# A change to a kernel

A Trainium2 kernel in Tile for eight cores. Each change is traced through the code before it is run; then its result is given, and at the end why.

## The inputs

From the reference program:

~~~python
kernel_name = 'mk_hybrid_d1_jaxref_r8_6f90a3'
~~~

The reference program's inputs, by name, type and shape, before any split over the cores:

~~~text
L0_attn_a_x: bfloat16 [4, 1024, 128]
L0_attn_a_w_attn: bfloat16 [256, 128]
L0_attn_a_b_attn: bfloat16 [256]
L0_attn_a_w_k2: bfloat16 [128, 128]
L0_attn_a_b_k2: bfloat16 [128]
L0_attn_a_w_proj: bfloat16 [128, 128]
L0_attn_a_b_proj: bfloat16 [128]
L0_attn_b_W_in: bfloat16 [128, 512]
L0_attn_b_conv_w: bfloat16 [256, 1, 4]
L0_attn_b_conv_b: bfloat16 [256]
L0_attn_b_W_x: bfloat16 [256, 96]
L0_attn_b_W_dt: bfloat16 [64, 256]
L0_attn_b_b_dt: bfloat16 [256]
L0_attn_b_A_log: bfloat16 [256, 16]
L0_attn_b_D: bfloat16 [256]
L0_attn_b_W_out: bfloat16 [256, 128]
L0_ffn_sw1: bfloat16 [128, 256]
L0_ffn_sw2: bfloat16 [128, 256]
L0_ffn_sw3: bfloat16 [256, 128]
L0_ffn_ew1: bfloat16 [8, 128, 256]
L0_ffn_ew2: bfloat16 [8, 128, 256]
L0_ffn_ew3: bfloat16 [8, 256, 128]
L0_ffn_rw: bfloat16 [128, 8]
L0_ffn_rb: bfloat16 [8]
~~~

## The kernel

This version passes the check below.

~~~python
import contextlib
import numpy as np
from concourse import mybir, bass
from concourse.libnrt import PhysicalAddress
from concourse.kernels.custom_comms.operand import DstId, remote_transfer
from concourse.kernels.custom_comms.subchip_allgather import plan
A = mybir.ActivationFunctionType
O = mybir.AluOpType
BF, HF, F32, U32 = mybir.dt.bfloat16, mybir.dt.float16, mybir.dt.float32, mybir.dt.uint32
T, D = 1024, 128
LS = [256, 512, 256]
NCH = len(LS)
ST = [sum(LS[:c]) for c in range(NCH)]
SC = 8.0 ** -0.5
def input_shard_spec():
    return {
        "L0_attn_a_x": (("core_a", "core_b"), None, None),
        "L0_attn_a_w_k2": ("hbm", None),
        "L0_attn_a_b_k2": ("hbm",),
        "L0_attn_b_W_dt": (None, "hbm"),
        "L0_attn_b_b_dt": ("hbm",),
        "L0_attn_b_A_log": ("hbm", None),
        "L0_attn_b_D": ("hbm",),
    }
class K:
    pass
def kernel(tc, ins, outs):
    nc = tc.nc
    V, S, G, PE = nc.vector, nc.scalar, nc.gpsimd, nc.tensor
    i_ = lambda n: ins["L0_" + n]
    k = K()
    with contextlib.ExitStack() as st:
        P = st.enter_context(tc.sbuf_pool(name="sb", bufs=1))
        PS = st.enter_context(tc.psum_pool(name="ps", bufs=1))
        DR = st.enter_context(tc.tile_pool(name="dr", bufs=1, space=bass.MemoryType.DRAM))
        def sb(name, shape, dt=HF, bufs=1):
            return P.tile(shape, dt, tag=name, name=name, bufs=bufs)
        def pt_(tag, bufs, shape=None, dt=F32):
            return PS.tile(shape or [128, 512], dt, tag=tag, name=tag, bufs=bufs)
        def pv():
            return pt_("pv", 1)
        def ab(dt=F32):
            return pt_("ab", 6, [128, 512] if dt == F32 else [128, 1024], dt)
        def acc():
            return pt_("acc", 1)
        def exp_table():
            if k.table != "exp":
                S.preload_act_table_set("natural_log_exp_and_others")
                k.table = "exp"
        def silu_table():
            if k.table != "silu":
                S.preload_act_table_set("silu_and_others")
                k.table = "silu"
        k.table = "exp0"
        yfull = [sb(f"yfull{c}", [128, 2, 2, LS[c] // 2]) for c in range(NCH)]
        xm = [sb(f"xm{c}", [128, 4 + LS[c]]) for c in range(NCH)]
        yrec = [sb(f"yrec{c}", [128, 2, LS[c] // 2]) for c in range(NCH)]
        every = [sb(f"every{c}", [128, 8, LS[c] // 256 * D], BF) for c in range(NCH)]
        cc = st.enter_context(tc.collective(
            replica_groups=[list(range(8))],
            shared_outs=[t[:] for t in yfull + xm + yrec + every], sems=4 * NCH))
        def send(slot, src_of, dst_of):
            for arm in tc.SwitchCoreId([mybir.EngineType.Pool], n=128):
                me = plan(2, 0)[arm.pa.phys]
                tr = []
                for d, w in enumerate(me.writes):
                    pa = PhysicalAddress.from_phys(w.dst)
                    tr.append(remote_transfer(
                        dst_ids=[DstId(rid=pa.rid, pnc=pa.pnc)], dma_engine_mask=w.engines,
                        remote_sem=cc.sems[slot].sem, src=src_of(d), dst=dst_of(me.rank)))
                cc.remote_dma_fused(tr)
        pid = nc.sync.partition_id()
        r = pid % 2
        nr = 1 - r
        pida = nc.scalar.partition_id()
        ra = pida % 2
        S.preload_act_table_set("exp_and_others")
        ii = np.arange(128)
        table = np.zeros((128, 384), np.float32)
        tsm = np.zeros((128, 18), np.float32)
        table[:, 0:128] = np.eye(128)
        blk = (ii[:, None] // 32 == ii[None] // 32) & (ii[:, None] % 32 < 8) & (ii[None] % 32 < 8)
        table[:, 128:256] = blk
        table[:, 256:384] = ii[:, None] < ii[None]
        tsm[:, 0:8] = np.arange(8)[None]
        tsm[8::32, 8] = 1.0
        tsm[0:64, 10:18] = ii[:64, None] // 8 == ii[None, :8]
        tabh = np.zeros((128, 128 + 256), np.float16)
        tabh[:, 0:128] = np.eye(128)
        for f in range(64):
            tabh[f, 128 + (f // 32) * 128 + 32 * ((f // 8) % 4) + f % 8] = 1.0
        vs = np.zeros((256, 64), np.float16)
        for c in range(2):
            for f in range(64):
                vs[c * 128 + 64 * c + f, f] = 1.0
        pat = np.zeros((2, 2048), np.float16)
        pat[0, 8::32] = 1.0
        tabd = nc.inline_tensor(table, name="tabd")
        tsmd = nc.inline_tensor(tsm, name="tsmd")
        tabhd = nc.inline_tensor(tabh, name="tabhd")
        vsd = nc.inline_tensor(vs, name="vsd")
        patd = nc.inline_tensor(pat, name="patd")
        xt = sb("xt", [128, 8, D], BF)
        xv = i_("attn_a_x")[0, :, :].rearrange("(n p) d -> p n d", p=128)
        nc.sync.dma_start(out=xt[:, 0:2, :], in_=xv[:, 0:2, :])
        th = sb("th", [128, 384])
        nc.scalar.dma_start(out=th[:], in_=tabhd[:, :])
        wnat = sb("wnat", [64, 3, D], BF)
        wa = i_("attn_a_w_attn").rearrange("(m h p) d -> p m h d", m=2, h=2)
        nc.scalar.dma_start(out=wnat[:, 2, :], in_=i_("attn_a_w_k2")[:, :])
        nc.sync.dma_start(out=wnat[:, 0:2, :].unsqueeze(2), in_=wa[:, :, bass.ds(r, 1), :])
        bnat = sb("bnat", [64, 3], BF)
        ba = i_("attn_a_b_attn").rearrange("(m h p) -> p m h", m=2, h=2)
        nc.sync.dma_start(out=bnat[:, 0:2].unsqueeze(2), in_=ba[:, :, bass.ds(r, 1)])
        nc.scalar.dma_start(out=bnat[:, 2:3], in_=i_("attn_a_b_k2").rearrange("(a b) -> a b", b=1)[:, :])
        tsmall = sb("tsmall", [128, 18], F32)
        nc.scalar.dma_start(out=tsmall[:], in_=tsmd[:, :])
        nc.sync.dma_start(out=xt[:, 2:6, :], in_=xv[:, 2:6, :])
        vsel = sb("vsel", [128, 64])
        nc.scalar.dma_start(out=vsel[:], in_=vsd[bass.ds(ra * 128, 128), :])
        nc.sync.dma_start(out=xt[:, 6:8, :], in_=xv[:, 6:8, :])
        vaug = sb("vaug", [128, 8, 8, 32])
        yar = sb("yar", [128, 8, 8, 32])
        eau = sb("eau", [128, 8, 8, 32])
        nc.sync.dma_start(out=vaug[:].rearrange("p a b c -> p (a b c)"), in_=patd[0:1, :].to_broadcast([128, 2048]))
        tab = sb("tab", [128, 384], F32)
        nc.sync.dma_start(out=tab[:], in_=tabd[:, :])
        nc.sync.dma_start(out=yar[:].rearrange("p a b c -> p (a b c)"), in_=patd[1:2, :].to_broadcast([128, 2048]))
        nc.sync.dma_start(out=eau[:].rearrange("p a b c -> p (a b c)"), in_=patd[1:2, :].to_broadcast([128, 2048]))
        xo = [sb(f"xo{c}", [128, LS[c] // 256, D], BF) for c in range(NCH)]
        for c in range(NCH):
            nc.sync.dma_start(out=xo[c][:], in_=i_("attn_a_x")[0, bass.ds(r * (LS[c] // 2) + ST[c], LS[c] // 2), :].rearrange("(n p) d -> p n d", p=128))
        wpn = sb("wpn", [128, D], BF)
        nc.sync.dma_start(out=wpn[:], in_=i_("attn_a_w_proj")[:, :])
        bpr = sb("bpr", [1, D], BF)
        nc.sync.dma_start(out=bpr[:], in_=i_("attn_a_b_proj").rearrange("(a b) -> a b", a=1)[:, :])
        w1 = sb("w1", [128, 9, 256], BF)
        w2 = sb("w2", [128, 9, 256], BF)
        w3 = sb("w3", [128, 9, 2, D], BF)
        rw = sb("rw", [128, 8], BF)
        rb = sb("rb", [1, 8], BF)
        nc.sync.dma_start(out=rw[:], in_=i_("ffn_rw")[:, :])
        nc.sync.dma_start(out=rb[:], in_=i_("ffn_rb").rearrange("(a b) -> a b", a=1)[:, :])
        nc.sync.dma_start(out=w1[:, 8, :], in_=i_("ffn_sw1")[:, :])
        nc.sync.dma_start(out=w2[:, 8, :], in_=i_("ffn_sw2")[:, :])
        nc.sync.dma_start(out=w3[:, 8], in_=i_("ffn_sw3")[:, :].rearrange("(a p) d -> p a d", p=128))
        nc.sync.dma_start(out=w1[:, 0:8, :], in_=i_("ffn_ew1")[:, :, :].rearrange("e p h -> p e h"))
        nc.sync.dma_start(out=w2[:, 0:8, :], in_=i_("ffn_ew2")[:, :, :].rearrange("e p h -> p e h"))
        for a in range(2):
            nc.sync.dma_start(out=w3[:, 0:8, a, :], in_=i_("ffn_ew3")[:, a * 128:(a + 1) * 128, :].rearrange("e p d -> p e d"))
        winx = sb("winx", [128, 2, D], BF)
        winz = sb("winz", [128, D], BF)
        cwb = sb("cwb", [128, 2, D, 4], BF)
        cb = sb("cb", [128, 2], BF)
        wx = sb("wx", [128, 2, 96], BF)
        wdt = sb("wdt", [64, D], BF)
        bdt = sb("bdt", [1, D], BF)
        alog = sb("alog", [128, 16], BF)
        dcol = sb("dcol", [128, 1], BF)
        wo = sb("wo", [128, 2, D], BF)
        win = i_("attn_b_W_in")
        cw = i_("attn_b_conv_w")[:, :, :].rearrange("c a k -> a c k")
        cbd = i_("attn_b_conv_b").rearrange("(a b) -> a b", b=1)
        for o, rr in enumerate((r, nr)):
            nc.sync.dma_start(out=winx[:, o, :], in_=win[:, bass.ds(rr * 128, 128)])
            nc.sync.dma_start(out=cwb[:, o], in_=cw[:, bass.ds(rr * 128, 128), :].to_broadcast([128, 128, 4]))
            nc.sync.dma_start(out=cb[:, o:o + 1], in_=cbd[bass.ds(rr * 128, 128), :])
            nc.sync.dma_start(out=wx[:, o, :], in_=i_("attn_b_W_x")[bass.ds(rr * 128, 128), :])
        nc.sync.dma_start(out=winz[:], in_=win[:, bass.ds(r * 128 + 256, 128)])
        nc.sync.dma_start(out=wdt[:], in_=i_("attn_b_W_dt")[:, :])
        nc.sync.dma_start(out=bdt[:], in_=i_("attn_b_b_dt").rearrange("(a b) -> a b", a=1)[:, :])
        nc.sync.dma_start(out=alog[:], in_=i_("attn_b_A_log")[:, :])
        nc.sync.dma_start(out=dcol[:], in_=i_("attn_b_D").rearrange("(a b) -> a b", b=1)[:, :])
        nc.sync.dma_start(out=wo[:], in_=i_("attn_b_W_out")[:, :].rearrange("(a p) d -> p a d", p=128))
        idf = tab[:, 0:128]
        blockm = tab[:, 128:256]
        strict = tab[:, 256:384]
        iota8 = tsmall[:, 0:8]
        row8 = tsmall[:, 8:9]
        headsel = tsmall[0:64, 10:18]
        idh = th[:, 0:128]
        sel = th[0:64, 128:384]
        idb = sb("idb", [128, 128], BF)
        ones = sb("ones", [1, 512])
        G.memset(ones[:], 1.0)
        epsc = sb("epsc", [128, 1], F32)
        G.memset(epsc[:], 1e-5)
        nhalf = sb("nhalf", [128, 8], F32)
        G.memset(nhalf[:], -0.5)
        def rstd(mv, ve, n, act=False):
            if act:
                exp_table()
                S.activation(ve[:, 0:n], mv[:, 0:n, 1], A.Ln, bias=epsc[:])
                S.activation(ve[:, 0:n], ve[:, 0:n], A.Exp, scale=-0.5)
                return
            V.tensor_scalar(ve[:, 0:n], mv[:, 0:n, 1], 1e-5, None, op0=O.add)
            G.tensor_tensor(ve[:, 0:n], ve[:, 0:n], nhalf[:, 0:n], op=O.pow)
        wpad = sb("wpad", [128, 3, 256], BF)
        selb = sb("selb", [64, 256], BF)
        def weights():
            V.tensor_copy(selb[:], sel)
            k.wps = ab(), ab()
            for m in range(3):
                PE.matmul(k.wps[m // 2][:, (m % 2) * 256:(m % 2) * 256 + 256], lhsT=wnat[:, m, :], rhs=selb[:], start=True, stop=True)
        def weights2():
            V.tensor_copy(wpad[:, 0:2, :].rearrange("p a b -> p (a b)"), k.wps[0][:])
            S.copy(wpad[:, 2, :], k.wps[1][:, 0:256])
        bcol = sb("bcol", [128, 2, 3], F32)
        bt = sb("bt", [128, 2], F32)
        def biases():
            ps = ab()
            for g in range(2):
                PE.matmul(ps[:, 3 * g:3 * g + 3], lhsT=selb[:, g * 128:(g + 1) * 128], rhs=bnat[:], start=(g == 0), stop=(g == 1))
            V.tensor_copy(bcol[:], ps[:, 0:6].rearrange("p (g m) -> p g m", g=2))
            V.tensor_scalar(bcol[:, :, 1], bcol[:, :, 1], row8, None, op0=O.add)
            V.tensor_scalar(bt[:], bcol[:, :, 2], 0.01 * SC, None, op0=O.mult)
        sq = sb("sq", [64, 2, D], F32)
        nr_ = sb("nr_", [64, 2], F32)
        half = sb("half", [64, 2], F32)
        G.memset(half[:], 0.5)
        def bound1():
            V.tensor_tensor(sq[:], wnat[:, 0:2, :], wnat[:, 0:2, :], op=O.mult)
            V.tensor_reduce(nr_[:], sq[:], axis=mybir.AxisListType.X, op=O.add)
            G.tensor_tensor(nr_[:], nr_[:], half[:], op=O.pow)
        def bound2():
            ba_ = sb("ba_", [64, 2], F32)
            pr_ = sb("pr_", [64, 1], F32)
            V.scalar_tensor_tensor(ba_[:], bnat[:, 0:2], -1.0, bnat[:, 0:2], op0=O.mult, op1=O.max)
            V.scalar_tensor_tensor(nr_[:], nr_[:], 11.32, ba_[:], op0=O.mult, op1=O.add)
            V.tensor_tensor(pr_[:], nr_[:, 0:1], nr_[:, 1:2], op=O.mult)
            k.pr = pr_
        def bound3():
            pr_ = k.pr
            mb = sb("mb", [1, 1], F32)
            fl = sb("fl", [1, 1], mybir.dt.int32)
            ps = ab()
            PE.matmul(ps[0:1, 0:8], lhsT=pr_[:], rhs=headsel, start=True, stop=True)
            V.tensor_reduce(mb[:], ps[0:1, 0:8], axis=mybir.AxisListType.X, op=O.max)
            V.tensor_scalar(fl[:], mb[:], 60.0 / SC, None, op0=O.is_gt)
            k.fl = fl
        def flag():
            k.flag = nc.values_load(k.fl[0:1, 0:1], engines=(mybir.EngineType.PE, mybir.EngineType.DVE), min_val=0, max_val=1)
        def true_max(cs):
            with tc.If(k.flag > 0):
                nm = sb("nm", [128, 8, 32], HF)
                mrow = sb("mrow", [128, 8, 2], F32)
                ps, pt = ab(), ab(HF)
                V.memset(nm[:], 0.0)
                for t in range(ST[cs[0]] // 128, (ST[cs[-1]] + LS[cs[-1]]) // 128):
                    ts = slice(t * 128, t * 128 + 128)
                    w = (t + 1) * 128
                    for h in range(8):
                        g, j = h // 4, h % 4
                        rows = slice(32 * j, 32 * j + 8)
                        for i, o in enumerate(range(0, w, 512)):
                            n = min(512, w - o)
                            PE.matmul(ps[:, 0:n], lhsT=qT[rows, g, ts], rhs=kT[rows, g, o:o + n], start=True, stop=True, tile_position=(32 * j, 0))
                            if o + n == w:
                                V.scalar_tensor_tensor(ps[:, n - 128:n], strict, -1e30, ps[:, n - 128:n], op0=O.mult, op1=O.add)
                            V.tensor_reduce(mrow[:, h, i:i + 1], ps[:, 0:n], axis=mybir.AxisListType.X, op=O.max)
                    if w > 512:
                        V.tensor_tensor(mrow[:, :, 0], mrow[:, :, 0], mrow[:, :, 1], op=O.max)
                    V.tensor_scalar(nm[:, :, 8], mrow[:, :, 0], -1.0, None, op0=O.mult)
                    for g in range(2):
                        PE.transpose(pt[:, g * 128:(g + 1) * 128], nm[:, 4 * g:4 * g + 4, :].rearrange("p j i -> p (j i)"), idh)
                    V.tensor_tensor(qT[:, :, ts], qT[:, :, ts], pt[:, 0:256].rearrange("p (g t) -> p g t", g=2), op=O.add)
        xn = sb("xn", [128, 8, D])
        xnT = sb("xnT", [128, T + 1])
        qT = sb("qT", [128, 2, T])
        kT = sb("kT", [128, 2, T])
        qaT = sb("qaT", [128, 2, T])
        kaT = sb("kaT", [128, 2, T])
        katok = sb("katok", [128, 8, 256])
        vsh = sb("vsh", [128, 8, 64])
        k.S = None
        xst = sb("xst", [128, 8, 6], F32)
        xmv = sb("xmv", [128, 8, 2], F32)
        xve = sb("xve", [128, 8], F32)
        def xstats(lo, hi):
            a, b = lo // 128, hi // 128
            for t in range(a, b):
                V.bn_stats(xst[:, t, :], xt[:, t, :])
            for t in range(a, b):
                V.bn_aggr(xmv[:, t, :], xst[:, t, :])
        def xrstd(lo, hi):
            a, b = lo // 128, hi // 128
            rstd(xmv[:, a:b], xve[:, a:b], b - a)
        def xapply(lo, hi):
            a, n = lo // 128, (hi - lo) // 128
            ps = ab(HF)
            for t in range(a, a + n):
                V.tensor_scalar(xn[:, t, :], xt[:, t, :], xmv[:, t, 0:1], xve[:, t:t + 1], op0=O.subtract, op1=O.mult)
            for t in range(n):
                PE.transpose(ps[:, t * 128:(t + 1) * 128], xn[:, a + t, :], idh)
            V.tensor_copy(xnT[:, lo:hi], ps[:, 0:hi - lo])
        def qk(lo, hi):
            w = hi - lo
            for g in range(2):
                gs = slice(g * 128, g * 128 + 128)
                p1 = ab()
                PE.matmul(p1[:, 0:w], lhsT=wpad[:, 0, gs], rhs=xnT[:, lo:hi], start=True, stop=True)
                V.tensor_scalar(qT[:, g, lo:hi], p1[:, 0:w], bcol[:, g, 0:1], None, op0=O.add)
                p1 = ab()
                PE.matmul(p1[:, 0:w], lhsT=wpad[:, 1, gs], rhs=xnT[:, lo:hi], start=True, stop=True)
                S.activation(kT[:, g, lo:hi], p1[:, 0:w], A.Identity, bias=bcol[:, g, 1:2])
        def vproj(lo, hi):
            ps = ab()
            a, n = lo // 128, (hi - lo) // 128
            for t in range(n):
                PE.matmul(ps[:, t * 64:(t + 1) * 64], lhsT=xnT[:, lo + t * 128:lo + t * 128 + 128], rhs=vsel[:], start=(t == 0), stop=(t == n - 1))
            V.tensor_copy(vaug[:, a:a + n, :, 0:8], ps[:, 0:n * 64].rearrange("p (t h i) -> p t h i", t=n, h=8))
        def qaka(lo, hi):
            w = hi - lo
            for g in range(2):
                gs = slice(g * 128, g * 128 + 128)
                V.scalar_tensor_tensor(qaT[:, g, lo:hi], qT[:, g, lo:hi], 0.02, qT[:, g, lo:hi], op0=O.mult, op1=O.min)
                p2 = ab()
                PE.matmul(p2[:, 0:w], lhsT=wpad[:, 2, gs], rhs=xnT[:, lo:hi], start=True, stop=True)
                S.activation(kaT[:, g, lo:hi], p2[:, 0:w], A.Tanh, bias=bt[:, g:g + 1], scale=0.01 * SC)
                V.tensor_scalar(kaT[:, g, lo:hi], kaT[:, g, lo:hi], 0.5 * SC, 0.5 * SC, op0=O.mult, op1=O.add)
        def vshift(ts):
            ps = ab()
            for t in ts:
                o = t * 128 + 1
                PE.matmul(ps[:, (t - ts[0]) * 64:(t - ts[0] + 1) * 64], lhsT=xnT[:, o:o + 128], rhs=vsel[:], start=(t == ts[0]), stop=(t == ts[-1]))
            n = len(ts)
            V.tensor_copy(vsh[:, ts[0]:ts[0] + n, :], ps[:, 0:n * 64].rearrange("p (t f) -> p t f", t=n))
        def katoks(lo, hi):
            a, n = lo // 128, (hi - lo) // 128
            for g in range(2):
                ps = ab(HF)
                for t in range(n):
                    PE.transpose(ps[:, t * 128:(t + 1) * 128], kaT[:, g, lo + t * 128:lo + t * 128 + 128], idh)
                V.tensor_copy(katok[:, a:a + n, g * 128:(g + 1) * 128], ps[:, 0:n * 128].rearrange("p (t f) -> p t f", t=n))
        class Attn:
            def __init__(self, c):
                self.c, self.kb0, self.L, self.s0 = c, ST[c] // 128, LS[c], ST[c]
                kb0 = self.kb0
                if LS[c] == 512:
                    packs = [[(kb, 0)] for kb in range(kb0)] + [[(kb0, 0)], [(kb0 + 1, 1), (kb0 + 3, 3)], [(kb0 + 2, 2)]]
                else:
                    packs = [[(kb, 0), (kb + 1, 0)] for kb in range(0, kb0, 2)] + [[(kb0, 0), (kb0 + 1, 1)]]
                self.work = [(g, pk) for g in range(2) for pk in packs]
                self.i = 0
                self.pend = []
                self.y = [None, None]
                self.late = []
            def score(self):
                c, L, s0 = self.c, self.L, self.s0
                g, pk = self.work[self.i]
                self.i += 1
                off, segs = 0, []
                for kb, dq in pk:
                    segs.append((kb, dq, off, L - 128 * dq))
                    off += L - 128 * dq
                pts = [sb("pt", [128, 2, 512], BF, 4) for _ in range(2)]
                s_ = [ab() for _ in range(4)]
                for kb, dq, o, w in segs:
                    for j in range(4):
                        rows = slice(32 * j, 32 * j + 32)
                        PE.matmul(s_[j][:, o:o + w], lhsT=kT[rows, g, kb * 128:kb * 128 + 128],
                                  rhs=qT[rows, g, s0 + 128 * dq:s0 + L], start=True, stop=True, tile_position=(32 * j, 0))
                for j in range(4):
                    S.activation(pts[j // 2][:, j % 2, 0:off], s_[j][:, 0:off], A.Exp, scale=SC)
                for pt in pts:
                    for kb, dq, o, w in segs:
                        if kb >= self.kb0:
                            G.affine_select(out=pt[:, :, o:o + 128], in_=pt[:, :, o:o + 128], pattern=[[0, 2], [1, 128]],
                                            compare_op=O.is_ge, fill=0.0, base=0, channel_multiplier=-1)
                self.pend.append((g, pts, segs))
            def pvmm(self):
                g, pts, segs = self.pend.pop(0)
                first = self.y[g] is None
                if first:
                    self.y[g] = pv()
                last = self.kb0 + 2 if self.L == 512 else self.kb0 + 1
                for kb, dq, o, w in segs:
                    for j in range(4):
                        PE.matmul(self.y[g][32 * j:32 * j + 32, 128 * dq:self.L], lhsT=vaug[:, kb, 4 * g + j, :], rhs=pts[j // 2][:, j % 2, o:o + w],
                                  start=first, stop=(kb == last), tile_position=(0, 32 * j))
                    first = False
                if segs[-1][0] == last:
                    self.late.append(lambda: self.finish(g))
            def fin(self):
                while self.late:
                    self.late.pop(0)()
            def fin1(self):
                late, self.late = self.late, []
                for f in late:
                    f()
            def step(self, n=1):
                for _ in range(n):
                    if self.i < len(self.work):
                        if k.table == "silu":
                            exp_table()
                        self.score()
                        self.fin1()
                        if len(self.pend) > 1:
                            self.pvmm()
                    elif self.pend:
                        self.fin1()
                        self.pvmm()
                    else:
                        self.fin1()
            def gen(self):
                while self.i < len(self.work) or self.pend or self.late:
                    self.step(1)
                    yield
            def finish(self, g):
                kb0, L, n = self.kb0, self.L, self.L // 128
                ysb = sb("ysb", [128, 512], F32, 2)
                V.tensor_copy(ysb[:, 0:L], self.y[g][:, 0:L])
                ytp = ab()
                for t in range(n):
                    PE.transpose(ytp[:, t * 128:(t + 1) * 128], ysb[:, t * 128:(t + 1) * 128], idf)
                self.late.append(lambda: self.finish2(g, ytp))
            def finish2(self, g, ytp):
                kb0, L, n = self.kb0, self.L, self.L // 128
                rec = sb("rec", [128, 4, 4], F32, 2)
                yt4 = ytp[:, 0:L].rearrange("p (t j i) -> p t j i", t=n, j=4)
                V.reciprocal(rec[:, 0:n], yt4[:, :, :, 8])
                tsl = slice(kb0, kb0 + n)
                V.tensor_tensor(yar[:, tsl, 4 * g:4 * g + 4, 0:8], yt4[:, :, :, 0:8], rec[:, 0:n].unsqueeze(3).to_broadcast([128, n, 4, 8]), op=O.mult)
                V.tensor_tensor(eau[:, tsl, 4 * g:4 * g + 4, 0:8], vsh[:, tsl].rearrange("p t (h i) -> p t h i", h=8)[:, :, 4 * g:4 * g + 4],
                                yar[:, tsl, 4 * g:4 * g + 4, 0:8], op=O.subtract)
        def ma_gen(c):
            LO = LS[c] // 2
            ysend = sb(f"ysend{c % 2}", [128, 2, 2, LO], HF, 1)
            mas = {}
            def scores(tp, jp):
                if jp == 0:
                    mas[tp] = sb("w4", [128, 4, 512], HF, 4)[:].rearrange("p j (a q) -> p j a q", q=128)
                s_ = ab(), ab()
                for tt in range(2):
                    t = ST[c] // 128 + 2 * tp + tt
                    ts = slice(t * 128, t * 128 + 128)
                    for g in range(2):
                        for jj in range(2):
                            rows = slice(32 * (2 * jp + jj), 32 * (2 * jp + jj) + 8)
                            PE.matmul(s_[jj][:, tt * 256 + g * 128:tt * 256 + g * 128 + 128], lhsT=kaT[rows, g, ts], rhs=qaT[rows, g, ts],
                                      start=True, stop=True, tile_position=(rows.start, 0))
                for jj in range(2):
                    if c == 2 and jj:
                        mo = mas[tp][:, 2 * jp + jj]
                        S.copy(mo, s_[jj][:].rearrange("p (a q) -> p a q", q=128))
                        G.affine_select(out=mo, in_=mo, pattern=[[0, 4], [1, 128]], compare_op=O.is_gt, fill=0.0, base=0, channel_multiplier=-1)
                        continue
                    V.tensor_tensor(mas[tp][:, 2 * jp + jj], s_[jj][:].rearrange("p (a q) -> p a q", q=128),
                                    strict.unsqueeze(1).to_broadcast([128, 4, 128]), op=O.mult)
            for tp in range(LS[c] // 256):
                scores(tp, 0)
                yield
                scores(tp, 1)
                yield
            for tp in range(LS[c] // 256):
                yT = acc()
                ma = mas[tp]
                for tt in range(2):
                    t = ST[c] // 128 + 2 * tp + tt
                    ts = slice(t * 128, t * 128 + 128)
                    sn = None
                    if t < 7:
                        sp = ab()
                        for g in range(2):
                            so = sp[:, g * 128:g * 128 + 128]
                            PE.matmul(so, lhsT=katok[:, t, g * 128:g * 128 + 128], rhs=eau[:, t, 4 * g:4 * g + 4, :].rearrange("p j i -> p (j i)"), start=(g == 0), stop=(g == 1 and k.S is None))
                            if k.S is not None:
                                PE.matmul(so, lhsT=idh, rhs=k.S[:, g, :], start=False, stop=(g == 1))
                        sn = sb("Sst", [128, 2, 128], HF, 3)
                        V.tensor_tensor(sn[:], sp[:, 0:256].rearrange("p (g f) -> p g f", g=2), blockm.unsqueeze(1).to_broadcast([128, 2, 128]), op=O.mult)
                    for g in range(2):
                        yo = yT[:, g * 256 + tt * 128:g * 256 + tt * 128 + 128]
                        PE.matmul(yo, lhsT=yar[:, t, 4 * g:4 * g + 4, :].rearrange("p j i -> p (j i)"), rhs=idh, start=(tt == 0 and g == 0), stop=False)
                        for j in range(4):
                            PE.matmul(yo[32 * j:32 * j + 32], lhsT=eau[:, t, 4 * g + j, :], rhs=ma[:, j, tt * 2 + g, :], start=False, stop=(tt == 1 and g == 1 and t == 0), tile_position=(0, 32 * j))
                    if k.S is not None:
                        for g in range(2):
                            yo = yT[:, g * 256 + tt * 128:g * 256 + tt * 128 + 128]
                            PE.matmul(yo, lhsT=k.S[:, g, :], rhs=qaT[:, g, ts], start=False, stop=(tt == 1 and g == 1))
                    if sn is not None:
                        k.S = sn
                    yield
                if LO == 128:
                    V.tensor_copy(ysend[:].rearrange("p h g t -> p g h t"), yT[:].rearrange("p (g h t) -> p g h t", g=2, h=2))
                else:
                    V.tensor_copy(ysend[:, tp], yT[:].rearrange("p (g t) -> p g t", g=2))
                yield
            send(c, lambda d: ysend[:, d], lambda s: yfull[c][:, s])
        x1, x2, x3 = [[sb(f"x{i}_{c}", [128, LS[c] // 256, D], F32) for c in range(NCH)] for i in (1, 2, 3)]
        x4 = [sb(f"x4_{c}", [128, LS[c] // 256, D], BF) for c in range(NCH)]
        wpp = sb("wpp", [128, 4, 128], BF)
        bprh = sb("bprh", [1, D], BF)
        fl_ = lambda t: t[:].rearrange("p t d -> p (t d)")
        def proj(c):
            n = LS[c] // 256
            cc.wait_inc(cc.sems[c], 16, acquire=[yfull[c][:]], expected_ns=2500)
            ps = ab()
            for t in range(n):
                o = ps[:, t * 128:(t + 1) * 128]
                PE.matmul(o, lhsT=ones[:, 0:128], rhs=bprh[:], start=(t == 0), stop=False)
                for s in range(2):
                    for g in range(2):
                        PE.matmul(o, lhsT=yfull[c][:, s, g, t * 128:(t + 1) * 128], rhs=wpp[:, 2 * s + g, :], start=False, stop=(t == n - 1 and s == 1 and g == 1))
            V.tensor_tensor(fl_(x1[c]), ps[:, 0:n * 128], fl_(xo[c]), op=O.add)
        def normT(tiles, xT, act=False):
            n = len(tiles)
            xf = sb("xf", [128, 2, D], HF, 2)
            stt = sb("stt", [128, 2, 6], F32, 3)
            mv = sb("mv", [128, 2, 2], F32, 3)
            ve = sb("ve", [128, 2], F32, 3)
            for t, x_ in enumerate(tiles):
                V.bn_stats(stt[:, t, :], x_)
            for t in range(n):
                V.bn_aggr(mv[:, t, :], stt[:, t, :])
            rstd(mv, ve, n, act)
            yield
            for t, x_ in enumerate(tiles):
                V.tensor_scalar(xf[:, t, :], x_, mv[:, t, 0:1], ve[:, t:t + 1], op0=O.subtract, op1=O.mult)
            ps = ab(HF)
            for t in range(n):
                PE.transpose(ps[:, t * 128:(t + 1) * 128], xf[:, t, :], idh)
            yield
            V.tensor_copy(xT[:, 0:n * 128], ps[:, 0:n * 128])
        EXP = [8] + list(range(8))
        class FFN:
            def __init__(self, tiles, act=False, alt=False, pool=False):
                self.act, self.alt, self.pool = act, alt, pool
                self.tiles, self.n, self.N = tiles, len(tiles), 128 * len(tiles)
                self.xT = sb("xT", [128, 256], HF, 2)
            def gen(self):
                yield from normT([t[0] for t in self.tiles], self.xT, self.act)
                self.sl8 = sb("sl8", [128, 512], HF, 2)
                if self.alt:
                    self.sl = sb("w4", [128, 4, 512], HF, 4)[:].rearrange("p a b -> p (a b)")
                else:
                    self.sl = sb("sl", [128, 8, 512], HF, 1)[:].rearrange("p a b -> p (a b)")
                yield from self.a([8])
                yield from self.gates()
                yield from self.a(range(2, 8))
                yield from self.b()
            def gates(self):
                n = self.n
                lg = ab()
                for t in range(n):
                    o = lg[:, t * 8:t * 8 + 8]
                    PE.matmul(o, lhsT=self.xT[:, t * 128:(t + 1) * 128], rhs=rw[:], start=(t == 0), stop=False)
                    PE.matmul(o, lhsT=ones[:, 0:128], rhs=rb[:], start=False, stop=(t == n - 1))
                lgs, mx, mi, mf, gd, gw, g1, g2 = [sb(nm, [128, 2, w], dt, 2) for nm, w, dt in (
                    ("lgs", 8, F32), ("mx", 8, F32), ("mi", 8, U32), ("mf", 2, F32), ("gd", 1, F32), ("gw", 2, F32), ("g1", 8, F32), ("g2", 8, F32))]
                gt = self.gt = sb("gt", [128, 2, 8], HF, 2)
                V.tensor_copy(lgs[:, 0:n], lg[:, 0:n * 8].rearrange("p (t e) -> p t e", t=n))
                for t in range(n):
                    V.max(mx[:, t, :], lgs[:, t, :])
                V.tensor_tensor(gd[:, 0:n], mx[:, 0:n, 0:1], mx[:, 0:n, 1:2], op=O.subtract)
                self.a1(range(0, 2))
                silu_table()
                S.activation(gd[:, 0:n], gd[:, 0:n], A.Tanh, scale=0.5)
                for t in range(n):
                    V.max_index(mi[:, t, :], mx[:, t, :], lgs[:, t, :])
                V.tensor_copy(mf[:, 0:n], mi[:, 0:n, 0:2])
                yield
                V.tensor_scalar(gw[:, 0:n, 0:1], gd[:, 0:n], 0.5, 0.5, op0=O.mult, op1=O.add)
                V.tensor_scalar(gw[:, 0:n, 1:2], gd[:, 0:n], -0.5, 0.5, op0=O.mult, op1=O.add)
                for t in range(n):
                    V.tensor_scalar(g1[:, t, :], iota8, mf[:, t, 0:1], gw[:, t, 0:1], op0=O.is_equal, op1=O.mult)
                    V.tensor_scalar(g2[:, t, :], iota8, mf[:, t, 1:2], gw[:, t, 1:2], op0=O.is_equal, op1=O.mult)
                V.tensor_tensor(gt[:, 0:n], g1[:, 0:n], g2[:, 0:n], op=O.add)
                yield
            def a1(self, es):
                for _ in self.a(es):
                    pass
            def a(self, es):
                silu_table()
                N = self.N
                per = 512 // (2 * N)
                es = list(es)
                for i in range(0, len(es), per):
                    blk = es[i:i + per]
                    w = 2 * N * len(blk)
                    sf = ab()[:]
                    for q, e in enumerate(blk):
                        for h in range(2):
                            o = (2 * q + h) * N
                            PE.matmul(sf[:, o:o + N], lhsT=w1[:, e, h * 128:(h + 1) * 128], rhs=self.xT[:, 0:N], start=True, stop=True)
                    so = self.sl8[:, 0:w] if blk[0] == 8 else self.sl[:, blk[0] * 2 * N:blk[0] * 2 * N + w]
                    S.activation(so, sf[:, 0:w], A.Silu)
                    yield
            def b(self):
                N, n, xT, gt = self.N, self.n, self.xT, self.gt
                if self.alt:
                    xg = sb("w4", [128, 4, 512], HF, 4)[:].rearrange("p a b -> p (a b)")[:, 0:1024].rearrange("p (e t) -> p e t", e=8)
                else:
                    xg = sb("xg", [128, 8, 256], HF, 1)
                da = pv() if self.alt else acc()
                pend = []
                per = 512 // N
                def down():
                    e, hh = pend.pop(0)
                    for h in range(2):
                        for t in range(n):
                            PE.matmul(da[:, t * 128:(t + 1) * 128], lhsT=hh[:, h * N + t * 128:h * N + (t + 1) * 128], rhs=w3[:, e, h, :],
                                      start=(e == 8 and h == 0 and t == 0), stop=(e == 7 and h == 1 and t == n - 1))
                def gate(e0):
                    s_ = ab()
                    for e in range(per):
                        for t in range(n):
                            o = e * N + t * 128
                            PE.matmul(s_[:, o:o + 128], lhsT=gt[:, t, e0 + e:e0 + e + 1].to_broadcast([128, 128]), rhs=idh,
                                      start=(o == 0), stop=(o == 384))
                    (G if self.pool else V).tensor_tensor(xg[:, e0:e0 + per, 0:N], s_[:].rearrange("p (b c) -> p b c", b=per), xT[:, 0:N].unsqueeze(1).to_broadcast([128, per, N]), op=O.mult)
                todo = list(range(0, 8, per))
                for e in EXP:
                    xr = xT[:, 0:N] if e == 8 else xg[:, e, 0:N]
                    s_ = ab()
                    for h in range(2):
                        PE.matmul(s_[:, h * N:(h + 1) * N], lhsT=w2[:, e, h * 128:(h + 1) * 128], rhs=xr, start=True, stop=True)
                    hh = sb("hh", [128, 512], HF, 3)
                    V.tensor_tensor(hh[:, 0:2 * N], self.sl8[:, 0:2 * N] if e == 8 else self.sl[:, e * 2 * N:(e + 1) * 2 * N], s_[:, 0:2 * N], op=O.mult)
                    pend.append((e, hh))
                    if e == 8:
                        gate(todo.pop(0))
                        if todo:
                            gate(todo.pop(0))
                    elif todo and e % 2 == 0:
                        gate(todo.pop(0))
                    if len(pend) > 1:
                        down()
                    yield
                while pend:
                    down()
                yield
                for t, (xi, xo_) in enumerate(self.tiles):
                    V.tensor_tensor(xo_, da[:, t * 128:(t + 1) * 128], xi, op=O.add)
        tl1 = lambda c: [(x1[c][:, t, :], x2[c][:, t, :]) for t in range(LS[c] // 256)]
        tl2 = lambda c: [(x3[c][:, t, :], x4[c][:, t, :]) for t in range(LS[c] // 256)]
        wk = sb("wk", [128, 2, 4, D])
        cbf = sb("cbf", [128, 2], F32)
        na = sb("na", [128, 16], F32)
        dd = sb("dd", [128, 128])
        dcf = sb("dcf", [128, 1], F32)
        k.h = None
        wpz = sb("wpz", [128, 4, 4, 32], BF)
        bpr2 = sb("bpr2", [1, D], F32)
        def late_consts():
            S.activation(na[:], alog[:], A.Exp)
            G.memset(wpz[:], 0.0)
            G.tensor_copy(wpz[:, :, :, 0:8], wpn[:].rearrange("p (s j i) -> p s j i", s=4, j=4))
            G.tensor_scalar(bpr2[:], bpr[:], 2.0, None, op0=O.mult)
            G.tensor_copy(bprh[:], bpr2[:])
        def late_consts1():
            V.tensor_copy(idb[:], idh)
            ps = ab(BF)
            for s in range(4):
                PE.transpose(ps[:, s * 128:(s + 1) * 128], wpz[:, s].rearrange("p j i -> p (j i)"), idb[:])
            V.tensor_copy(wpp[:].rearrange("p s d -> p (s d)"), ps[:, 0:512])
        def late_consts2():
            G.memset(xm[0][:, 0:4], 0.0)
            G.tensor_scalar(na[:], na[:], -1.0, None, op0=O.mult)
            for o in range(2):
                for q in range(4):
                    G.tensor_tensor(wk[:, o, q, :], winx[:, o, :], cwb[:, o, :, q], op=O.mult)
            G.tensor_copy(cbf[:], cb[:])
            G.tensor_copy(dcf[:], dcol[:])
            G.tensor_scalar(dd[:], idf, dcf[:, 0:1], None, op0=O.mult)
        def mamba_in(c, act=False):
            LO = LS[c] // 2
            xT = sb("xT2", [128, 256], HF, 2)
            yield from normT([x2[c][:, t, :] for t in range(LO // 128)], xT, act)
            send(NCH + c, lambda d: xT[:, 0:LO], lambda s: xm[c][:, 4 + s * LO:4 + (s + 1) * LO])
        class Mamba:
            def __init__(self, c):
                self.c, self.L = c, LS[c]
            def head(self):
                c, L = self.c, self.L
                cc.wait_inc(cc.sems[NCH + c], 16, acquire=[xm[c][:]], expected_ns=2500)
                silu_table()
                xc = self.xc = sb("xc", [128, 2, 512], HF, 2)
                for o in range(2):
                    s_ = ab()
                    for q in range(4):
                        PE.matmul(s_[:, 0:L], lhsT=wk[:, o, q, :], rhs=xm[c][:, 1 + q:1 + q + L], start=(q == 0), stop=(q == 3))
                    S.activation(xc[:, o, 0:L], s_[:, 0:L], A.Silu, bias=cbf[:, o:o + 1])
                    yield
                xd = ab()
                for o in range(2):
                    PE.matmul(xd[0:96, 0:L], lhsT=wx[:, o, :], rhs=xc[:, o, 0:L], start=(o == 0), stop=(o == 1))
                zp = ab()
                PE.matmul(zp[:, 0:L], lhsT=winz[:], rhs=xm[c][:, 4:4 + L], start=True, stop=True)
                self.zs = sb("zs", [128, 512], HF, 2)
                S.activation(self.zs[:, 0:L], zp[:, 0:L], A.Silu)
                if c + 1 < NCH:
                    V.tensor_copy(xm[c + 1][:, 0:4], xm[c][:, L:L + 4])
                yield
                xds = self.xds = sb("xds", [96, 512], HF, 2)
                V.tensor_copy(xds[:, 0:L], xd[0:96, 0:L])
                scr = DR.tile([32, L], HF, tag=f"scr{c}", name=f"scr{c}")
                nc.sync.dma_start(out=scr[:, :], in_=xds[64:96, 0:L])
                self.bcs = []
                per = 512 // L
                for q in range(0, 4, per):
                    bc = sb("bc", [128, 2, 2048], HF, 2)
                    bv = bc[:, :, 0:4 * per * L].rearrange("p w (n l) -> p w n l", l=L)
                    for w in range(2):
                        nc.sync.dma_start(out=bv[:, w], in_=scr[16 * w + 4 * q:16 * w + 4 * (q + per), :].unsqueeze(0).to_broadcast([128, 4 * per, L]))
                    for i in range(per):
                        self.bcs.append(bv[:, :, 4 * i:4 * i + 4])
                dl = ab()
                PE.matmul(dl[:, 0:L], lhsT=bdt[:], rhs=ones[:, 0:L], start=True, stop=False)
                PE.matmul(dl[:, 0:L], lhsT=wdt[:], rhs=xds[0:64, 0:L], start=False, stop=True)
                t1 = sb("t1", [128, 512], F32)
                self.delta = delta = sb("delta", [128, 512], F32, 2)
                exp_table()
                S.activation(t1[:, 0:L], dl[:, 0:L], A.Abs)
                S.activation(t1[:, 0:L], t1[:, 0:L], A.Exp, scale=-1.0)
                S.activation(t1[:, 0:L], t1[:, 0:L], A.Ln, bias=1.0)
                yield
                V.scalar_tensor_tensor(delta[:, 0:L], dl[:, 0:L], 0.0, t1[:, 0:L], op0=O.max, op1=O.add)
                self.u = sb("u", [128, 512], HF, 2)
                V.tensor_tensor(self.u[:, 0:L], delta[:, 0:L], xc[:, 0, 0:L], op=O.mult)
                self.hn = sb("hn", [128, 16], HF, 2)
                self.yp, self.hcs, self.dAs, self.bbs = None, [], [], []
            def decay(self, q):
                exp_table()
                L = self.L
                per = 512 // L
                if q % per == 0:
                    self.w4 = sb("w4", [128, 4, 512], HF, 4)[:].rearrange("p a b -> p (a b)")[:, 0:4 * per * L].rearrange("p (a b) -> p a b", b=L)
                dA = self.w4[:, q % per * 4:q % per * 4 + 4]
                for n in range(4):
                    S.activation(dA[:, n], self.delta[:, 0:L], A.Exp, scale=na[:, 4 * q + n:4 * q + n + 1])
                self.dAs.append(dA)
            def drive(self, q, eng=None):
                if q < len(self.bbs):
                    return
                L, bc = self.L, self.bcs[q]
                bb = sb("bb", [128, 4, 512], HF, 2)
                w = 512 // L
                for n in range(0, 4, w):
                    (eng or G).tensor_tensor(bb[:, n:n + w, 0:L], bc[:, 0, n:n + w, 0:L], self.u[:, 0:L].unsqueeze(1).to_broadcast([128, w, L]), op=O.mult)
                self.bbs.append(bb)
            def scans(self):
                L = self.L
                w = 512 // L
                self.drive(0)
                for q in range(4):
                    if q < 3:
                        self.drive(q + 1)
                    hs, bc = sb("hs", [128, 4, 512], HF, 4), self.bcs[q]
                    for n in range(4):
                        V.tensor_tensor_scan(hs[:, n, 0:L], self.dAs[q][:, n], self.bbs[q][:, n, 0:L], 0.0 if k.h is None else k.h[:, 4 * q + n:4 * q + n + 1], O.mult, O.add)
                        yield
                    V.tensor_copy(self.hn[:, 4 * q:4 * q + 4], hs[:, :, L - 1])
                    last = q == 3
                    if not last:
                        for n in range(0, 2, w):
                            G.tensor_tensor(hs[:, n:n + w, 0:L], hs[:, n:n + w, 0:L], bc[:, 1, n:n + w, 0:L], op=O.mult)
                    n0 = 0 if last else 2
                    V.tensor_tensor(hs[:, n0:4, 0:L], hs[:, n0:4, 0:L], bc[:, 1, n0:4, 0:L], op=O.mult)
                    self.hcs.append(hs)
                    if self.c > 0 and q > 0:
                        self.ysum(q - 1)
                    yield
            def ysum(self, q):
                L = self.L
                if self.yp is None:
                    self.yp = pv() if self.c > 0 else acc()
                    PE.matmul(self.yp[:, 0:L], lhsT=dd[:], rhs=self.xc[:, 0, 0:L], start=True, stop=False)
                for n in range(4):
                    PE.matmul(self.yp[:, 0:L], lhsT=idh, rhs=self.hcs[q][:, n, 0:L], start=False, stop=(q == 3 and n == 3))
            def tail(self):
                for q in range(4) if self.c == 0 else [3]:
                    self.ysum(q)
                k.h = self.hn
                c, L = self.c, self.L
                ym = sb("ym", [128, 512], HF, 2)
                V.tensor_tensor(ym[:, 0:L], self.yp[:, 0:L], self.zs[:, 0:L], op=O.mult)
                send(2 * NCH + c, lambda d: ym[:, d * (L // 2):(d + 1) * (L // 2)], lambda s: yrec[c][:, s])
        def mamba_out(c):
            n = LS[c] // 256
            cc.wait_inc(cc.sems[2 * NCH + c], 16, acquire=[yrec[c][:]], expected_ns=2500)
            ps = ab()
            for t in range(n):
                for s in range(2):
                    PE.matmul(ps[:, t * 128:(t + 1) * 128], lhsT=yrec[c][:, s, t * 128:(t + 1) * 128], rhs=wo[:, s, :], start=(t == 0 and s == 0), stop=(t == n - 1 and s == 1))
            V.tensor_tensor(fl_(x3[c]), ps[:, 0:n * 128], fl_(x2[c]), op=O.add)
        def bcast(c):
            cc.remote_dma_broadcast_einops(every[c][:], fl_(x4[c]), remote_sem=cc.sems[3 * NCH + c], repeat="R p f -> S p R f")
        def store(c):
            n = LS[c] // 256
            cc.wait_inc(cc.sems[3 * NCH + c], 16, acquire=[every[c][:]], expected_ns=3000)
            ev = every[c][:].rearrange("p (b r) (t d) -> p b r t d", b=4, t=n)
            ov = outs[0][:, ST[c]:ST[c] + LS[c], :].rearrange("b (r t p) d -> p b r t d", r=2, t=n)
            for r_ in range(2):
                for t in range(n):
                    (nc.sync if r_ else nc.scalar).dma_start(out=ov[:, :, r_, t], in_=ev[:, :, r_, t])
        def along(main, *side, n=None):
            while n is None or n > 0:
                if next(main, k) is k:
                    return
                for g, m in side:
                    take(g, m)
                n = None if n is None else n - 1
        def take(g, n):
            for _ in range(n):
                next(g, k)
        R = [(0, 256), (256, 768), (768, 1024)]
        ET = mybir.EngineType
        with tc.manual_schedule(engines={ET.Activation, ET.DVE, ET.PE, ET.Pool}):
            G.memset(xnT[:, T:T + 1], 0.0)
            xstats(*R[0])
            xrstd(*R[0])
            weights()
            xapply(*R[0])
            bound1()
            weights2()
            biases()
            qk(*R[0])
            bound2()
            bound3()
            xstats(*R[1])
            xrstd(*R[1])
            flag()
            AT = [Attn(c) for c in range(NCH)]
            M = [Mamba(c) for c in range(NCH)]
            true_max([0])
            AT[0].score()
            xapply(*R[1])
            AT[0].score()
            qk(*R[1])
            true_max([1])
            a1, a2 = AT[1].gen(), AT[2].gen()
            vproj(*R[0])
            vshift([0, 1])
            take(a1, 1)
            AT[0].pvmm()
            qaka(*R[0])
            AT[0].pvmm()
            AT[0].fin()
            katoks(*R[0])
            take(a1, 1)
            late_consts()
            m0 = ma_gen(0)
            take(m0, 1)
            take(a1, 1)
            late_consts1()
            xstats(*R[2])
            xrstd(*R[2])
            late_consts2()
            take(m0, 1)
            vproj(*R[1])
            take(m0, 1)
            take(a1, 1)
            along(m0)
            take(a1, 1)
            qaka(*R[1])
            take(a1, 1)
            proj(0)
            xapply(*R[2])
            m1 = ma_gen(1)
            f = FFN(tl1(0)).gen()
            take(f, 1)
            vshift([2, 3, 4, 5])
            take(a1, 1)
            take(f, 1)
            take(a1, 1)
            katoks(*R[1])
            take(a1, 1)
            take(m1, 1)
            take(a1, 1)
            take(m1, 1)
            take(f, 1)
            take(a1, 1)
            take(f, 2)
            take(a1, 1)
            take(m1, 1)
            AT[1].fin()
            take(f, 3)
            take(m1, 1)
            take(m1, 2)
            qk(*R[2])
            true_max([2])
            take(a2, 1)
            take(m1, 2)
            along(m1)
            take(a2, 1)
            along(f, n=4)
            proj(1)
            fb = FFN(tl1(1)).gen()
            take(fb, 1)
            take(a2, 1)
            along(f)
            i0 = mamba_in(0)
            take(i0, 1)
            take(fb, 1)
            along(i0)
            f = fb
            vproj(*R[2])
            vshift([6, 7])
            take(f, 9)
            qaka(*R[2])
            along(M[0].head())
            for q in range(4):
                M[0].decay(q)
            s0 = M[0].scans()
            take(f, 4)
            take(a2, 1)
            along(f, n=3)
            along(f, (s0, 1))
            along(mamba_in(1))
            take(s0, 4)
            katoks(*R[2])
            h = M[1].head()
            take(a2, 1)
            along(h, (s0, 2))
            along(a2, (s0, 2))
            along(s0)
            M[0].tail()
            M[1].decay(0)
            m2 = ma_gen(2)
            along(m2)
            M[1].decay(1)
            proj(2)
            mamba_out(0)
            f = FFN(tl1(2) + tl2(0)).gen()
            along(f, n=2)
            s1 = M[1].scans()
            take(s1, 1)
            along(f, (s1, 1), n=5)
            take(f, 4)
            M[1].decay(2)
            M[1].decay(3)
            for _ in range(10):
                along(f, n=2)
                take(s1, 1)
            along(f)
            along(mamba_in(2, act=True))
            bcast(0)
            take(s1, 3)
            along(M[2].head(), (s1, 1))
            for q in range(4):
                M[2].decay(q)
            along(s1)
            M[2].drive(0)
            M[2].drive(1)
            M[1].tail()
            s2 = M[2].scans()
            store(0)
            take(s2, 4)
            mamba_out(1)
            f = FFN(tl2(1)).gen()
            along(f, (s2, 1), n=11)
            along(f, (s2, 1), n=5)
            along(s2)
            M[2].tail()
            along(f, n=3)
            mamba_out(2)
            f2 = FFN(tl2(2), alt=True).gen()
            along(f, (f2, 2))
            bcast(1)
            along(f2)
            bcast(2)
            store(1)
            store(2)
~~~

## The check

Each version is built for the chip and then run in the instruction-level simulator with its race detector on. The run must end, and the outputs must be finite and agree with the reference within bounds. A version can fail by a data race, a semaphore race, a deadlock, NaN or inf, wrong values, a read of memory that it has not written, or a refusal by the build. The simulator fills memory that was never written with NaN and refuses most reads of bytes that still belong to an earlier tile. Tile gives a tile its slot at its first write; tiles of one tag take their slots in the order in which the code first writes them, while other ready work may be reordered; a deadlock over slots is found when the kernel is built.

## Change 1, to the kernel above

~~~diff
--- before.py
+++ after.py
@@ -829,54 +829,55 @@
             qk(*R[1])
             true_max([1])
             a1, a2 = AT[1].gen(), AT[2].gen()
+            xstats(*R[2])
+            xrstd(*R[2])
             vproj(*R[0])
+            take(a1, 1)
+            AT[0].pvmm()
+            vproj(*R[1])
             vshift([0, 1])
-            take(a1, 1)
-            AT[0].pvmm()
-            qaka(*R[0])
+            AT[0].fin1()
             AT[0].pvmm()
             AT[0].fin()
+            take(a1, 1)
+            qaka(*R[0])
+            take(a1, 1)
             katoks(*R[0])
-            take(a1, 1)
             late_consts()
             m0 = ma_gen(0)
             take(m0, 1)
             take(a1, 1)
             late_consts1()
-            xstats(*R[2])
-            xrstd(*R[2])
+            take(m0, 1)
+            take(a1, 1)
+            take(m0, 1)
+            xapply(*R[2])
+            take(a1, 1)
+            take(m0, 1)
+            vshift([2, 3, 4, 5])
+            take(a1, 1)
+            qaka(*R[1])
+            along(m0)
+            take(a1, 1)
+            katoks(*R[1])
+            take(a1, 1)
+            m1 = ma_gen(1)
+            take(m1, 1)
+            take(a1, 1)
             late_consts2()
-            take(m0, 1)
-            vproj(*R[1])
-            take(m0, 1)
-            take(a1, 1)
-            along(m0)
-            take(a1, 1)
-            qaka(*R[1])
-            take(a1, 1)
+            take(m1, 1)
             proj(0)
-            xapply(*R[2])
-            m1 = ma_gen(1)
+            take(a1, 1)
             f = FFN(tl1(0)).gen()
             take(f, 1)
-            vshift([2, 3, 4, 5])
-            take(a1, 1)
-            take(f, 1)
-            take(a1, 1)
-            katoks(*R[1])
-            take(a1, 1)
-            take(m1, 1)
-            take(a1, 1)
-            take(m1, 1)
-            take(f, 1)
-            take(a1, 1)
-            take(f, 2)
             take(a1, 1)
             take(m1, 1)
             AT[1].fin()
+            take(f, 2)
+            take(m1, 1)
+            take(f, 2)
+            take(m1, 2)
             take(f, 3)
-            take(m1, 1)
-            take(m1, 2)
             qk(*R[2])
             true_max([2])
             take(a2, 1)
~~~

### Trace

1. Hunk inventory, all inside the manual schedule.
 - `xstats(*R[2])`, `xrstd(*R[2])` rise to before `vproj(*R[0])`: xst, xmv, xve tiles 6-7.
 - `vproj(*R[1])` rises above `vshift([0, 1])`: vaug tiles 2-5, one `ab` bank each. Both now follow `AT[0].pvmm()`.
 - A new `AT[0].fin1()` sits between the two pvmm calls: ysb, one `ab` bank, the `pv` bank.
 - `qaka(*R[0])` drops below `AT[0].fin()`.
 - `xapply(*R[2])`, `vshift([2, 3, 4, 5])`, `katoks(*R[1])` rise; `late_consts2()` and `proj(0)` drop.
 - Takes of a1, m0, m1 and f are interleaved anew. No shape or semaphore index changes.

2. Does `AT[0].fin1()` break the single `pv` slot? For chunk 0 the two works are g=0 and g=1, each with segments (0,0),(1,1). The first pvmm writes y[0] and appends `finish(0)`. fin1 runs it: the ysb copy reads y[0], transposes fill ytp, and `finish2` is appended to the fresh list. The second pvmm takes `pv` after that copy, and `fin()` runs finish2(0), finish(1), finish2(1). The slot's reader now precedes its next writer in the code.

3. Do four `pt` slots suffice? Two chunk-0 scores hold all four. The first a1 score's exps await slots freed by pvmm(0), which follows those score matmuls on PE. The score matmuls need four of six `ab` banks, and pvmm(0) needs vaug 0-1, the earlier exps and their `affine_select` masks. The second a1 take comes after pvmm(1), which frees the other pair. No cycle forms.

4. vshift operands. `vshift([0, 1])` reads xnT columns 1..256; column 256 comes from `xapply(*R[1])`, written earlier. It stands before `AT[0].fin()`, whose finish2 reads vsh 0-1. `vshift([2, 3, 4, 5])` reads 257..768; column 768 comes from `xapply(*R[2])`, now before it, with its stats earlier still.

5. Is vsh 2-5 ready for chunk 1? a1 has ten works (five packs per g); pvmm lags by one. Step 6 pops pack (4,2), late gains finish(0); step 7 runs it; step 8 runs finish2(0). The new takes number 7 right after the vshift and 8 after `along(m0)`, so vsh precedes. vaug tile 2 is first read in step 4, well after `vproj(*R[1])`.

6. End of a1: take 11 after `proj(0)` does the last pvmm, take 12 runs finish(1), `AT[1].fin()` runs finish2(1). m1's takes: 1, 2, 3 are scores, then fin, 4 is a score, 5 and 6 are tiles 2 and 3. Thus eau, yar for both g are written before m1 reads them. katok 2-5 and qaka R1 come before `ma_gen(1)`.

7. m0: two scores after `qaka(*R[0])`, then tiles 0 and 1 (reads eau, yar, katok 0-1, all written), then the copy and send. `yT = acc()` of m0 is copied before m1's fifth take claims `acc`.

8. f gets 1+2+2+3 = 8 takes, as before: normT 2, a([8]) 1, gates 2, a(2..8) 3 blocks. `da = acc()` is therefore still claimed in `along(f, n=4)`, after `along(m1)`.

9. Six `ab` banks: ytp is held from step 7 to step 8 while qaka R1, the rest of m0 and a four-bank score pass; 1+4 fits. After step 12 one ytp plus two score banks fit. The normT bank is written and copied inside one `take(f, 2)`.

10. `late_consts2()` after m0's send: it writes na, wk, cbf, dcf, dd and xm[0] columns 0:4. First reads are in `M[0].head()` and decay. Remote arrivals hit columns from 4, disjoint. na's Exp in `late_consts()` is earlier.

11. `proj(0)` needs wpp (late_consts1) and bprh (late_consts), both before it; m0's send precedes its wait, so the cores cannot await each other there.

12. Tables: the Tanh of qaka R0 and R1 runs under the initial `exp_and_others`, which the Trainium skill's activation page lists as holding tanh; f's `silu_table()` comes after both. a2's step restores exp.

13. Weighing: the riskiest new access is finish2 of chunk 1 at step 8 reading vsh 2-5, closed by `vshift([2, 3, 4, 5])` before take 7 and `xapply(*R[2])` before that. No fault was found; a pass is forecast.

Verdict before the run: it passes the check (chance of passing: 90 in 100).

### Result

The version passed the check.

## Why change 1 passed

A near version deadlocked:

~~~text
concourse.bass_interp.DeadlockException: Deadlock detected!
Tile pv_668 (needed by I-669, InstMatmult from kernel.py::379) is waiting for a slot of tag 'pv' (without tag= or offset=, a tile's tag is its name) of pool 'ps' (bufs=1); all of that tag's slots are held by pv_663.
If the tiles on a line above must be live at the same time, raise bufs= for their tag or give some of them another tag.
Core 0, ins I-670, InstMatmult from kernel.py::379 deadlocked waiting for instruction I-669, InstMatmult from kernel.py::379 to start in instruction I-670
[cut]
~~~

From that version to this one:

~~~diff
--- before.py
+++ after.py
@@ -837,9 +837,9 @@
             vproj(*R[1])
             vshift([0, 1])
+            AT[0].fin1()
+            AT[0].pvmm()
             AT[0].fin()
             take(a1, 1)
-            AT[0].pvmm()
             qaka(*R[0])
-            AT[0].fin()
             take(a1, 1)
             katoks(*R[0])
~~~

The tag `pv` has one bank in pool `ps`, and every `Attn` object claims it in `pvmm` through `self.y[g] = pv()`. It is freed only after `V.tensor_copy(ysb[:, 0:L], self.y[g][:, 0:L])` in `finish`. The delicate place is the second take of a1: its `step` scores, finds two pending entries and calls `pvmm`, so chunk 1 claims `pv` and keeps it over five packs until its own `finish(0)` at take 7.

Here `AT[0].fin1()`, `AT[0].pvmm()` and `AT[0].fin()` all precede that take, so both chunk 0 tiles are written and copied out first.

The near version puts `take(a1, 1)` before the second `AT[0].pvmm()`. Chunk 0's g=1 matmul then stands on PE ahead of the remaining chunk 1 matmuls while it needs the bank they must finish with. The message states this: `pv_668` waits for the slot of tag 'pv' with bufs=1 held by `pv_663`. Likely `pv_668` is `AT[0].y[1]` and `pv_663` is `AT[1].y[0]`.

The first kernel also kept this order: its second `AT[0].pvmm()` and `AT[0].fin()` precede the second a1 take. The rule is in the message and the code: one slot, held until its last reader, with PE in written order. The build finds the cycle, so no program reaches a chip.

The trace in hindsight. The forecast was right. Step 2 ordered only the two chunk 0 claims of `pv` around `finish(0)`, an order that the near version has as well, so it did not decide the result. It did not count chunk 1 as another claimant of that bank. Step 3 recorded the protecting order, "The second a1 take comes after pvmm(1)", but used it only for the `pt` slots; the near run shows that the same order guards `pv`. Step 13 therefore named vsh 2-5 as the riskiest access and missed the shared bank. Recounted: ten a1 works, `finish2(0)` of chunk 1 at step 8, vaug tile 2 first read at step 4, twelve a1 takes, eight f takes, all correct. Step 10 is wrong on one detail: after `late_consts2()`, `dd` is first read in `ysum`, which `M[0].tail()` calls, not in `head` or `decay`; that is later still, so its conclusion holds. The pass settles that the `ab` and `pt` slots suffice.

To carry over. When generator steps are interleaved anew, list every object that claims a one-buffer PSUM tag, and check that all matmuls of each claim precede the next claimant's first write on the in-order PE stream, and that nothing its copy out needs stands behind that write, also across chunks.
